# A change to a kernel

A Trainium2 kernel in raw Bass. Each change is traced through the code before it is run; then its result is given, and at the end why.

## The inputs

From the reference program:

~~~python
kernel_name = 'mk_decoder_postln_d1_seqx_r4_02fa18'
~~~

The reference program's inputs, by name, type and shape:

~~~text
x: float32 [32, 256, 256]
ctx_1024: float32 [32, 77, 256]
L0_attn_qkv_w: float32 [48, 256]
L0_attn_qkv_b: float32 [48]
L0_attn_proj_w: float32 [256, 256]
L0_attn_proj_b: float32 [256]
L0_ffn_bn_gamma: float32 [256]
L0_ffn_bn_beta: float32 [256]
L0_ffn_w_q: float32 [2048, 256]
L0_ffn_keys_p: float32 [8, 64, 2, 128]
L0_ffn_down: float32 [16384, 256]
L0_ffn_up: float32 [16384, 256]
~~~

## The kernel

This version passes the check below. Parts that the changes do not touch are left out, as marked.

~~~python
from contextlib import ExitStack
import concourse.bass as bass
from concourse import mybir
F32 = mybir.dt.float32
I32 = mybir.dt.int32
U32 = mybir.dt.uint32
ALU = mybir.AluOpType
ACT = mybir.ActivationFunctionType
AX = mybir.AxisListType
P = 128
BIG = 1e30
TINY = 1e-30
EPS = 1e-5
def decoder_layer(nc, x, xT, ctx_rows_d, ctx_cols_d, wqkvT_d, bqkv_d, projT_d, projb_d, gamma_d, beta_d, wq_d,
                  keysT_d, table_d, out_d):
    NB, S2, C = ctx_rows_d.shape
    T = x.shape[0] // NB
    NT = T // P
    CC = C // P
    HS = wqkvT_d.shape[1] // 3
    NHEAD = C // HS
    TILES = x.shape[0] // P
    KD, NPH, NK = keysT_d.shape
    NH = NPH // 2
    K = 8
    NE, W2 = table_d.shape
    NG = 4
    RG = (S2 + NG - 1) // NG
    RP = NG * RG
    W = T + 1
    SLOTS = 4
    assert NB == P // NG and C == T == 2 * P and W2 == 2 * C and NK == 64 and KD == P and NH == 2 * SLOTS
    ctx = ExitStack()
    with ctx:
        def sb(name, shape, dt=F32):
            return ctx.enter_context(nc.sbuf_tensor(name, shape, dt))
        def sem(name):
            return ctx.enter_context(nc.semaphore(name))
        x1_d = nc.dram_tensor("x1_scratch", (x.shape[0], C), F32, kind="Internal").ap()
        x2_d = nc.dram_tensor("x2_scratch", (x.shape[0], C), F32, kind="Internal").ap()
        dist_d = nc.dram_tensor("dist_scratch", (NB, RP * T), F32, kind="Internal").ap()
        bank = [ctx.enter_context(nc.psum_tensor(f"bank{i}", [P, 512], F32)) for i in range(8)]
        ident = sb("ident", [P, P])
# ... lines 44 to 46 left out
        causal = sb("causal", [P, NT, P])
        ones = sb("ones", [P, RP])
        fold = sb("fold", [P, NB])
        wqk = sb("wqk", [P, CC, 48])
        wv = sb("wv", [P, CC, HS])
        bias_qk = sb("bias_qk", [48, 1])
        bias_v = sb("bias_v", [P, HS])
        proj = sb("proj", [HS + 1, C])
        gamma = sb("gamma", [P, CC])
        beta = sb("beta", [P, CC])
# ... lines 57 to 62 left out
        bn_shift = sb("bn_shift", [P, CC])
        bn_tmp = sb("bn_tmp", [P, CC])
        eps_col = sb("eps_col", [P, 1])
        w_in = sem("w_in")
        wq_in = sem("wq_in")
        ctx_in = [sem(f"ctx_in{i}") for i in range(NB // 8)]
        consts = sem("consts")
# ... lines 70 to 74 left out
        xT_in = [sem(f"xT_in{i}") for i in range(2)]
        qkv_mm = sem("qkv_mm")
        qk_ready = sem("qk_ready")
        v_ready = sem("v_ready")
        wei_mm = sem("wei_mm")
        weid_ready = sem("weid_ready")
        weio_ready = sem("weio_ready")
# ... lines 82 to 117 left out
        pool_rests, dve_rests, act_rests = sem("pool_rests"), sem("dve_rests"), sem("act_rests")
        x2_in = [sem(f"x2_in{i}") for i in range(2)]
        x2c_ready = sem("x2c_ready")
        xT_mm = sem("xT_mm")
        xn_ready = sem("xn_ready")
        score_mm = sem("score_mm")
# ... lines 124 to 132 left out
        sum3_done = sem("sum3_done")
# ... lines 134 to 137 left out
        def rest(eng, spare):
            eng.sem_inc(spare, 1)
        def later(b, n):
            return not (isinstance(b, int) and b < n)
        def pipeline(eng, stages, peel, total=NB):
            def step(i, par):
                for stage, lag in stages:
                    if lag is None:
                        stage()
                        continue
                    b = i - lag
                    if not isinstance(b, int) or 0 <= b < total:
                        stage(b, (par + lag) % 2)
            for i in range(peel):
                step(i, i % 2)
            with eng.Fori(peel // 2, total // 2) as j:
                for par in range(2):
                    step(2 * j + par, par)
            for i in range(total, total + max(lag or 0 for _, lag in stages)):
                step(i, i % 2)
        def dmas(b, par):
            return 8 * (b - par) + 16
        with ExitStack() as st:
            def sa(name, shape, dt=F32):
                return st.enter_context(nc.sbuf_tensor(name, shape, dt))
# ... lines 163 to 166 left out
            xT_sb = sa("xT_sb", [P, 2, CC, T])
            qT = sa("qT", [HS, 2, T])
            kT = sa("kT", [HS, 2, T])
            v_sb = sa("v_sb", [P, 2, NT, HS])
            weiT = sa("weiT", [P, 2, 3, P])
            headT = sa("headT", [HS + 1, 2, T])
            y1 = sa("y1", [P, 2, NT, C])
# ... lines 174 to 180 left out
            x1sum = sa("x1sum", [P, 2, T])
            dist_sb = sa("dist_sb", [RP, 2, T])
            sq_scr = sa("sq_scr", [RP, 8, C])
            ps_qk, ps_v = bank[0][0:48, 0:T], bank[6][:, 0:NT * HS].rearrange("p (t d) -> p t d", t=NT)
            ps_wei = bank[1][:, 0:3 * P].rearrange("p (k t) -> p k t", k=3)
            ps_head = bank[2][0:HS, 0:T]
            ps_attn = bank[3][:, :].rearrange("p (t c) -> p t c", t=NT)
# ... lines 188 to 194 left out
            def _(sp):
                def one(ap, b):
                    return ap[bass.ds(b, 1)].rearrange("a p t c -> (a p) t c")
                def load_xT(b, par):
                    if isinstance(b, int) and b == 1:
                        for dst, src in ((projT[:, :], projT_d), (proj[HS:HS + 1, :], projb_d),
                                         (gamma[:, :], gamma_d), (beta[:, :], beta_d)):
                            sp.dma_start(dst, src).then_inc(p_in, 16)
                    if isinstance(b, int) and 2 <= b < 2 + NB // 8:
                        if b == 2:
                            sp.wait_ge(consts, 6)
                        some = slice(8 * (b - 2), 8 * (b - 1))
                        sp.dma_start(ctx_rows[0:S2, some, :], ctx_rows_d[some].rearrange("b s c -> s b c"))\
                            .then_inc(ctx_in[b - 2], 16)
                        sp.dma_start(ctx_cols[:, :, some, :],
                                     ctx_cols_d[:, some].rearrange("(k p) b s -> p k b s", k=CC))\
                            .then_inc(ctx_in[b - 2], 16)
                    if later(b, 2):
                        sp.wait_ge(qkv_mm, b - 1)
                    sp.dma_start(xT_sb[:, par], one(xTb, b)).then_inc(xT_in[par], 16)
                def load_x(b, par):
                    if later(b, 2):
                        sp.wait_ge(sum_done, b - 1)
                    sp.dma_start(x_sb[:, par], one(xb, b)).then_inc(x_in[par], 16)
                def store_x1(b, par):
                    sp.wait_ge(x1_ready, b + 1)
                    sp.dma_start(one(x1b, b), x1_sb[:, par]).then_inc(x1_out[par], 16)
                def store_dist(b, par):
                    sp.wait_ge(root_ready, b + 1)
                    sp.dma_start(dist_d[bass.ds(b, 1)].rearrange("a (i j) -> (a i) j", i=RP),
                                 dist_sb[:, par]).then_inc(dist_out[par], 16)
                for dst, src in ((wqk[:, :, 0:HS], wqkvT_d[:, 0:HS].rearrange("(k p) d -> p k d", k=CC)),
                                 (wqk[:, :, 32:32 + HS], wqkvT_d[:, HS:2 * HS].rearrange("(k p) d -> p k d", k=CC)),
                                 (wv[:, :, :], wqkvT_d[:, 2 * HS:].rearrange("(k p) d -> p k d", k=CC)),
                                 (bias_qk[0:HS, :], bqkv_d[0:HS]), (bias_qk[32:32 + HS, :], bqkv_d[HS:2 * HS]),
                                 (bias_v[:, :], bqkv_d[2 * HS:].rearrange("d a -> a d").to_broadcast([P, HS]))):
                    sp.dma_start(dst, src).then_inc(w_in, 16)
                pipeline(sp, [(load_xT, 0), (load_x, 5), (store_x1, 7), (store_dist, 10)], 12)
                for par in range(2):
                    sp.wait_ge(x1_out[par], 16 * NB // 2)
                    sp.wait_ge(dist_out[par], 16 * NB // 2)
            @block.gpsimd
            def _(pool):
                pool.memset(wqk[:, :, HS:32], 0.0)
                pool.memset(ones[:, :], 1.0)
                pool.memset(headT[:, :, :], 1.0)
                pool.memset(ctxm2[:, :, :, :], 0.0)
                pool.memset(eps_col[:, :], EPS)
                pool.memset(ident[:, :], 0.0)
                pool.memset(causal[:, :, :], 1.0)
                pool.iota(iota_i[:, :], [[1, T]], base=0, channel_multiplier=0)
                pool.drain()
                pool.affine_select(out=ident[:, :], in_=ident[:, :], compare_op=ALU.not_equal, fill=1.0, base=0,
                                   pattern=[[-1, P]], channel_multiplier=1)
                pool.affine_select(out=causal[:, :, :], in_=causal[:, :, :], compare_op=ALU.is_ge, fill=0.0,
                                   base=0, pattern=[[0, NT], [1, P]], channel_multiplier=-1)
                pool.drain()
                pool.memset(ctx_rows[64:RP, :, :], 0.0)
                pool.drain()
                pool.nop().then_inc(consts, 6)
                def squares(b, par):
                    pool.wait_ge(x1T_ready, b + 1)
                    pool.tensor_tensor(x1sq[:, :, :], x1T[:, par], x1T[:, par], ALU.mult)
                    pool.drain()
                    if later(b, 2):
                        pool.wait_ge(dist_mm, b - 1)
                    pool.tensor_tensor(x1sum[:, par, :], x1sq[:, 0, :], x1sq[:, 1, :], ALU.add).then_inc(sq_ready, 1)
                    pool.drain()
                pipeline(pool, [(squares, 0)], 2)
            @block.tensor
            def _(pe):
                def qkv(b, par):
                    pe.wait_ge(xT_in[par], dmas(b, par))
                    if later(b, 1):
                        pe.wait_ge(qk_ready, b)
                        pe.wait_ge(v_ready, b)
                    for c in range(CC):
                        pe.matmul(ps_qk, wqk[:, c, :], xT_sb[:, par, c, :], start=(c == 0), stop=(c == CC - 1))
                    for t in range(NT):
                        for c in range(CC):
                            mm = pe.matmul(ps_v[:, t, :], xT_sb[:, par, c, t * P:(t + 1) * P], wv[:, c, :],
                                           start=(c == 0), stop=(c == CC - 1))
                    mm.then_inc(qkv_mm, 1)
                def wei(b, par):
                    pe.wait_ge(qk_ready, b + 1)
                    if later(b, 1):
                        pe.wait_ge(weio_ready, b)
                    pe.matmul(ps_wei[:, 0, :], kT[:, par, P:T], qT[:, par, P:T], start=True, stop=True)
                    pe.matmul(ps_wei[:, 1:3, :].rearrange("p k t -> p (k t)"), kT[:, par, 0:P], qT[:, par, :],
                              start=True, stop=True).then_inc(wei_mm, 1)
                def head(b, par):
                    pe.wait_ge(v_ready, b + 1)
                    pe.wait_ge(weid_ready, b + 1)
                    pe.wait_ge(weio_ready, b + 1)
# ... lines 289 to 304 left out
                def turn_x1(b, par):
# ... lines 306 to 308 left out
                    for c in range(CC):
                        for t in range(NT):
                            mm = pe.transpose(ps_x1T[:, c, t * P:(t + 1) * P], x1_sb[:, par, t, c * P:(c + 1) * P],
                                              ident[:, :])
                    mm.then_inc(x1T_mm, 1)
                def dist(b, par):
                    pe.wait_ge(ctxm2_ready, b + 1)
                    pe.wait_ge(x1T_ready, b + 1)
# ... lines 317 to 320 left out
                    pe.wait_ge(sq_ready, b + 1)
                    pe.matmul(ps_dist, ones[:, :], x1sum[:, par, :], start=False, stop=True).then_inc(dist_mm, 1)
                pe.wait_ge(consts, 6)
                pe.wait_ge(w_in, 16 * 6)
                pipeline(pe, [(qkv, 0), (wei, 1), (head, 2), (attn, 3), (turn_x1, 6), (dist, 7)], 10)
            @block.scalar
            def _(act):
                def qk(b, par):
                    act.wait_ge(qkv_mm, b + 1)
                    if later(b, 2):
                        act.wait_ge(wei_mm, b - 1)
                    act.activation(qT[:, par, :], ps_qk[0:HS, :], ACT.Identity, bias=bias_qk[0:HS, :])
                    act.activation(kT[:, par, :], ps_qk[32:32 + HS, :], ACT.Identity, bias=bias_qk[32:32 + HS, :])\
                        .then_inc(qk_ready, 1)
                def wei_off(b, par):
                    act.wait_ge(weid_ready, b + 1)
                    act.wait_ge(wei_mm, b + 1)
                    if later(b, 2):
                        act.wait_ge(head_mm, b - 1)
                    act.activation(weiT[:, par, 2, :], ps_wei[:, 2, :], ACT.Copy).then_inc(weio_ready, 1)
                def x1_cols(b, par):
                    act.wait_ge(x1T_mm, b + 1)
                    if later(b, 2):
                        act.wait_ge(dist_mm, b - 1)
                        act.wait_ge(sq_ready, b - 1)
                    act.activation(x1T[:, par], ps_x1T[:, :, :], ACT.Copy).then_inc(x1T_ready, 1)
                def ctx_scale(b, par):
                    if not later(b, 1):
                        for part in ctx_in:
                            act.wait_ge(part, 32)
                    if later(b, 2):
                        act.wait_ge(dist_mm, b - 1)
                    rest(act, act_rests)
                    act.activation(ctxm2[:, par, :, 0:S2],
                                   ctx_cols[:, :, bass.ds(b, 1), :].rearrange("p k a s -> p k (a s)"),
                                   ACT.Copy, scale=-2.0).then_inc(ctxm2_ready, 1)
                def head(b, par):
                    act.wait_ge(head_mm, b + 1)
                    if later(b, 2):
                        act.wait_ge(attn_mm, b - 1)
                    act.activation(headT[0:HS, par, :], ps_head, ACT.Copy).then_inc(head_ready, 1)
                def std(b, par):
                    act.wait_ge(var_ready, b + 1)
                    act.activation(sd1[:, par, :], mv1[:, par, :, 1], ACT.Sqrt, bias=eps_col[:, :])\
                        .then_inc(std_ready, 1)
                def root(b, par):
                    act.wait_ge(dist_ready, b + 1)
                    act.activation(dist_sb[:, par, :], dist_sb[:, par, :], ACT.Sqrt).then_inc(root_ready, 1)
                act.wait_ge(consts, 6)
                act.wait_ge(w_in, 96)
                pipeline(act, [(root, 9), (qk, 0), (head, 2), (std, 4), (wei_off, 1), (ctx_scale, 6), (x1_cols, 6)], 12)
            @block.vector
            def _(dve):
                def v(b, par):
                    dve.wait_ge(qkv_mm, b + 1)
                    if later(b, 2):
                        dve.wait_ge(head_mm, b - 1)
                    dve.tensor_tensor(v_sb[:, par], ps_v, bias_v[:, None, :].to_broadcast([P, NT, HS]), ALU.add)\
                        .then_inc(v_ready, 1)
                def wei_diag(b, par):
                    dve.wait_ge(wei_mm, b + 1)
                    if later(b, 2):
                        dve.wait_ge(head_mm, b - 1)
                    dve.tensor_tensor(weiT[:, par, 0:2, :], ps_wei[:, 0:2, :], causal[:, :, :], ALU.mult)\
                        .then_inc(weid_ready, 1)
                def dist(b, par):
                    dve.wait_ge(dist_mm, b + 1)
                    if later(b, 2):
# ... lines 389 to 391 left out
                def residual(b, par):
                    dve.wait_ge(attn_mm, b + 1)
                    dve.wait_ge(x_in[par], dmas(b, par))
                    dve.tensor_tensor(y1[:, par], ps_attn, x_sb[:, par], ALU.add).then_inc(sum_done, 1)
                def recip(b, par):
                    dve.wait_ge(std_ready, b + 1)
                    dve.reciprocal(rs1[:, par, :], sd1[:, par, :])
                def settle():
                    dve.drain()
                def stats(b, par):
                    for t in range(NT):
                        dve.bn_stats(out=st1[:, par, t, :], in_=y1[:, par, t, :])
                def aggr(b, par):
                    for t in range(NT):
                        last = dve.bn_aggr(out=mv1[:, par, t, :], in_=st1[:, par, t, :])
                    last.then_inc(var_ready, 1)
# ... lines 408 to 415 left out
                def norms(b, par):
                    if isinstance(b, int) and b < NB // 8:
                        dve.wait_ge(ctx_in[b], 32)
                        for k in range(8 * b, 8 * b + 8):
                            dve.tensor_tensor_reduce(out=sq_scr[:, k % 8, :], in0=ctx_rows[:, k, :],
                                                     in1=ctx_rows[:, k, :], scale=1.0, scalar=0.0, op0=ALU.mult,
                                                     op1=ALU.add, accum_out=ctx_norm[:, k:k + 1])
                def setup(b, par):
                    if not later(b, 1):
                        dve.wait_ge(p_in, 64)
                        dve.tensor_reduce(proj[0:HS, :], projT[:, :].rearrange("d (c h) -> d c h", h=NHEAD), AX.X,
                                          ALU.add).then_inc(setup_v, 1)
                        dve.tensor_copy(iota[:, :], iota_i[:, :])
                        dve.tensor_copy(iota8[:, :], iota_i[:, 0:K])
                        dve.tensor_reduce(fold[:, :], ident[:, :].rearrange("p (g b) -> p b g", g=NG), AX.X, ALU.add)
                dve.wait_ge(consts, 6)
                dve.wait_ge(w_in, 96)
                pipeline(dve, [(residual, 4), (recip, 5), (v, 0), (wei_diag, 1), (setup, 1), (settle, None), (norms, 4),
                               (stats, 4), (dist, 8), (scale, 5), (settle, None), (aggr, 4)], 10)
        with ExitStack() as st:
            def sw(name, shape, dt=F32):
                return st.enter_context(nc.sbuf_tensor(name, shape, dt))
# ... lines 438 to 467 left out
            def _(sp):
                for g in range(NG):
                    sp.dma_start(cost[NB * g:NB * (g + 1), :], dist_d[:, RG * T * g:RG * T * (g + 1)])\
                        .then_inc(cost_in[g], 16)
                sp.dma_start(keysT[:, :, :], keysT_d).then_inc(wq_in, 16)
                sp.dma_start(wq_rows[:, :, :], wq_d.rearrange("(g d) c -> d g c", g=NPH)).then_inc(wq_in, 16)
                def one(ap, b):
                    return ap[bass.ds(b, 1)].rearrange("a p t c -> (a p) t c")
                def load(b, par):
                    if later(b, 2):
                        sp.wait_ge(sum2_done, b - 1)
                    sp.dma_start(x1_sb[:, par], one(x1b, b)).then_inc(x1_in[par], 16)
                def store(b, par):
                    sp.wait_ge(x2_ready, b + 1)
                    sp.dma_start(one(x2b, b), x2_sb[:, par]).then_inc(x2_out[par], 16)
                pipeline(sp, [(load, 0), (store, 3)], 6)
                for par in range(2):
                    sp.wait_ge(x2_out[par], 16 * NB // 2)
            @block.gpsimd
            def _(pool):
                pool.memset(acc[:, :], BIG)
                pool.drain()
                pool.memset(acc[0:NB, 0:1], 0.0)
                pool.memset(best[:, :], BIG)
                pool.memset(lo_hi[:, :, :], 0.0)
                pool.memset(path[:, :], 0.0)
                pool.drain()
                pool.nop().then_inc(table_init, 1)
            @block.scalar
            def _(act):
                act.wait_ge(keymap_mm, 1)
                for i in range(4):
                    kc = act.activation(keymap[:, i // 2, (i % 2) * 512:(i % 2 + 1) * 512], ps_key[i][:, :], ACT.Copy)
                kc.then_inc(keymap_done, 1)
                act.wait_ge(bounds_mm, 1)
                act.activation(bounds[:, :, :], ps_bounds, ACT.Copy).then_inc(bounds_ready, 1)
                def std(b, par):
                    act.wait_ge(var2_ready, b + 1)
                    act.activation(sd2[:, par, :], mv2[:, par, :, 1], ACT.Sqrt, bias=eps_col[:, :])\
                        .then_inc(std2_ready, 1)
                def norm(b, par):
                    act.wait_ge(shift2_ready, b + 1)
                    if later(b, 2):
                        act.wait_ge(x2_out[par], dmas(b, par) - 16)
                        act.wait_ge(x2T_mm, b - 1)
                    for t in range(NT):
                        last = act.activation(x2_sb[:, par, t, :], y2[:, par, t, :], ACT.Identity,
                                              scale=rs2[:, par, t:t + 1], bias=nb2[:, par, t:t + 1])
                    last.then_inc(x2_ready, 1)
                pipeline(act, [(norm, 3), (std, 2)], 6)
                act.wait_ge(bnvar_ready, 1)
                act.activation(bn_tmp[:, :], bn_mv[:, :, 1], ACT.Sqrt, bias=eps_col[:, :]).then_inc(bnstd_ready, 1)
            @block.tensor
            def _(pe):
                pe.wait_ge(wq_in, 32)
                for c in range(CC):
                    for g in range(NPH):
                        mm = pe.matmul(ps_key[2 * c + g // NH][:, (g % NH) * NK:(g % NH + 1) * NK],
                                       wq_rows[:, g, c * P:(c + 1) * P], keysT[:, g, :], start=True, stop=True)
                mm.then_inc(keymap_mm, 1)
                pe.wait_ge(path_done, 1)
                for a in range(2):
                    mm = pe.matmul(ps_bounds[:, a, :], lo_hi[:, a, :], fold[:, :], start=True, stop=True)
                mm.then_inc(bounds_mm, 1)
                def warp(b, par):
                    pe.wait_ge(mask_ready, b + 1)
                    if later(b, 2):
                        pe.wait_ge(sum2_done, b - 1)
                    for t in range(NT):
                        mm = pe.matmul(ps_warp[par][:, t, :], mask[:, par, t * P:(t + 1) * P],
                                       ctx_rows[0:S2, bass.ds(b, 1), :].rearrange("s a c -> s (a c)"),
                                       start=True, stop=True)
                    mm.then_inc(warp_mm, 1)
                def turn(b, par):
                    pe.wait_ge(x2_ready, b + 1)
                    if later(b, 2):
                        pe.wait_ge(bn_done, b - 1)
                    for c in range(CC):
                        for t in range(NT):
                            mm = pe.transpose(ps_x2T[par][:, c, t * P:(t + 1) * P],
                                              x2_sb[:, par, t, c * P:(c + 1) * P], ident[:, :])
                    mm.then_inc(x2T_mm, 1)
                pe.wait_ge(keymap_done, 1)
                pipeline(pe, [(turn, 4), (warp, 1)], 6)
            @block.vector
            def _(dve):
                dve.wait_ge(table_init, 1)
                for g in range(NG):
# ... lines 556 to 558 left out
                    if g:
                        dve.tensor_copy(acc[q, 0:W], acc[NB * (g - 1):NB * g, RG * W:(RG + 1) * W])
                        dve.drain()
                    def row(r):
                        dve.tensor_tensor(best[q, bass.ds(r * T, T)], acc[q, bass.ds(r * W + 1, T)],
                                          acc[q, bass.ds(r * W, T)], ALU.min)
                        dve.drain()
                        dve.tensor_tensor_scan(acc[q, bass.ds(r * W + W + 1, T)], best[q, bass.ds(r * T, T)],
                                               cost[q, bass.ds(r * T, T)], BIG, ALU.min, ALU.add)
                        dve.drain()
                    U = 10
                    if rows // U > 1:
                        with dve.Fori(0, rows // U) as i:
                            for u in range(U):
                                row(i * U + u)
                    for r in range(rows // U * U if rows // U > 1 else 0, rows):
                        row(r)
                best3 = best[:, :].rearrange("p (r t) -> p r t", t=T)
                left3 = is_left[:, :].rearrange("p (r t) -> p r t", t=T)
                entry3 = entry[:, :].rearrange("p (r t) -> p r t", t=T)
# ... lines 579 to 588 left out
                dve.drain()
                dve.tensor_copy(best3[:, :, 0:1], entry3[:, :, 0:1])
                dve.tensor_tensor(best3[:, :, 1:T], entry3[:, :, 1:T], entry3[:, :, 0:T - 1], ALU.subtract)
                def climb(q, r, par):
                    dve.scalar_tensor_tensor(out=picked[q, par, :], in0=iota[q, :], scalar=path[q, bass.ds(r + 1, 1)],
                                             in1=best[q, bass.ds(r * T, T)], op0=ALU.is_le, op1=ALU.mult,
                                             accum_out=path[q, bass.ds(r, 1)])
                    dve.drain()
                for g in range(NG - 1, -1, -1):
# ... lines 598 to 601 left out
                        dve.tensor_copy(path[q, RG:RG + 1], path[NB * (g + 1):NB * (g + 2), 0:1])
                    dve.drain()
                    U = 10
                    if rows // U > 1:
                        with dve.Fori(0, rows // U) as j:
                            for u in range(U):
                                climb(q, j * -U + (rows - 1 - u), u % 2)
                    for r in range(rows - 1 - (rows // U * U if rows // U > 1 else 0), -1, -1):
                        climb(q, r, r % 2)
                for g in range(NG):
                    q, rows = slice(NB * g, NB * (g + 1)), min(RG, S2 - RG * g)
                    for a in range(2):
# ... lines 614 to 617 left out
                def masks_above(b, par):
                    dve.tensor_scalar(above[:, par, :], iota[0:S2, :], bounds[0:S2, 0, bass.ds(b, 1)], None, ALU.is_ge)
# ... lines 620 to 631 left out
                def stats(b, par):
                    for t in range(NT):
                        dve.bn_stats(out=st2[:, par, t, :], in_=y2[:, par, t, :])
# ... lines 635 to 638 left out
                def recip(b, par):
                    dve.wait_ge(std2_ready, b + 1)
                    dve.reciprocal(rs2[:, par, :], sd2[:, par, :])
# ... lines 642 to 651 left out
                def settle():
                    dve.drain()
# ... lines 654 to 667 left out
        with ExitStack() as st:
            def se(name, shape, dt=F32):
                return st.enter_context(nc.sbuf_tensor(name, shape, dt))
            HK = NH * K
            x2_sb = se("x2_tile", [P, 2, C])
            xnT = se("xnT", [P, CC, P])
            top = se("top", [P, 2, NH, K])
            top_i = se("top_i", [P, 2, NH, K], U32)
# ... lines 676 to 700 left out
            ROUTE_AT = 3
# ... lines 702 to 710 left out
            @block.sync
            def _(sp):
                def load(n, par):
                    if not (isinstance(n, int) and n < 2):
                        sp.wait_ge(sum3_done, n - 1)
                        sp.wait_ge(xT_mm, n - 1)
                        sp.wait_ge(x2c_ready, n - 1)
                    sp.dma_start(x2_sb[:, par], x2t[bass.ds(n, 1)].rearrange("a p c -> (a p) c"))\
                        .then_inc(x2_in[par], 16)
                def store(n, par):
                    sp.wait_ge(y_ready, n + 1)
                    sp.dma_start(outt[bass.ds(n, 1)].rearrange("a p c -> (a p) c"), yo[:, par])\
                        .then_inc(y_out[par], 16)
                load(0, 0)
                def step(n, par):
                    if not (isinstance(n, int) and n < 1):
                        pass
                    if not (isinstance(n, int) and n == TILES - 1):
                        load(n + 1, 1 - par)
                    if not (isinstance(n, int) and n < 1):
                        store(n - 1, 1 - par)
                tiles(sp, step)
                store(TILES - 1, 1)
                for par in range(2):
                    sp.wait_ge(y_out[par], 16 * TILES // 2)
            @block.gpsimd
            def _(pool):
                def step(n, par):
                    pool.wait_ge(idx_ready, n + 1)
                    for h in range(NH):
                        if not (isinstance(n, int) and n * NH + h < SLOTS):
                            pool.wait_ge(chunk_done, n * NH + (h + 1 - SLOTS))
                        rest(pool, pool_rests)
                        for k in range(K):
                            e = h * K + k
                            pool.indirect_dma_start(
                                out=rows[:, h % SLOTS, k, :], out_offset=None, in_=table_d,
                                in_offset=bass.IndirectOffsetOnAxis(ap=idx[:, par, e:e + 1], axis=0),
                            ).then_inc(gathered[h % SLOTS], 16)
                tiles(pool, step)
            @block.tensor
            def _(pe):
                def route(n, par):
                    pe.wait_ge(x2_in[par], 8 * (n - par) + 16)
                    if not (isinstance(n, int) and n < 1):
                        pe.wait_ge(xn_ready, n)
                    for c in range(CC):
                        mm = pe.transpose(ps_xT[:, c, :], x2_sb[:, par, c * P:(c + 1) * P], ident[:, :])
                    mm.then_inc(xT_mm, 1)
                    pe.wait_ge(xn_ready, n + 1)
                    if not (isinstance(n, int) and n < 1):
                        pe.wait_ge(scores_read, n)
                    for s in range(2):
                        for c in range(CC):
                            mm = pe.matmul(ps_score[s][:, :], xnT[:, c, :], keymap[:, c, s * 512:(s + 1) * 512],
                                           start=(c == 0), stop=(c == CC - 1))
                    mm.then_inc(score_mm, 1)
                def step(n, par):
                    for h in range(NH):
                        if h == 1 and not (isinstance(n, int) and n == TILES - 1):
                            route(n + 1, 1 - par)
                        pe.wait_ge(diag_ready, n * NH + (h + 1))
                        if h == 0 and not (isinstance(n, int) and n < 2):
                            pe.wait_ge(sum3_done, n - 1)
                        for k in range(K):
                            mm = pe.matmul(ps_out[par], diag[:, h % 2, k, :], rows[:, h % SLOTS, k, C:W2],
                                           start=(h == 0 and k == 0), stop=(h == NH - 1 and k == K - 1))
                        mm.then_inc(chunk_done, 1)
                route(0, 0)
                tiles(pe, step)
            @block.scalar
            def _(act):
                def route(n, par):
                    act.wait_ge(x2_in[par], 8 * (n - par) + 16)
                    if not (isinstance(n, int) and n < 2):
                        act.wait_ge(hid_ready, NH * (n - 1))
                    act.activation(ps_x2[par], x2_sb[:, par], ACT.Copy).then_inc(x2c_ready, 1)
                    act.wait_ge(xT_mm, n + 1)
                    if not (isinstance(n, int) and n < 1):
                        act.wait_ge(score_mm, n)
                    for c in range(CC):
                        last = act.activation(xnT[:, c, :], ps_xT[:, c, :], ACT.Identity, scale=bn_scale[:, c:c + 1],
                                              bias=bn_shift[:, c:c + 1])
                    last.then_inc(xn_ready, 1)
                def gates(n, par):
                    act.wait_ge(idx_ready, n + 1)
                    if not (isinstance(n, int) and n < 2):
                        act.wait_ge(coef_ready, NH * (n - 1))
                    act.activation(gate[:, par, :], sel[:, :, :].rearrange("p h k -> p (h k)"), ACT.Sigmoid)\
                        .then_inc(gate_ready, 1)
                def gelu(n, par, h):
                    act.wait_ge(hid_ready, n * NH + (h + 1))
                    act.activation(gel[:, par, h * K:(h + 1) * K], hid[:, par, h * K:(h + 1) * K], ACT.Gelu)\
                        .then_inc(gelu_ready, 1)
                def diags(n, par, h):
                    act.wait_ge(coef_ready, n * NH + (h + 1))
                    if not (isinstance(n, int) and n * NH + h < 2):
                        act.wait_ge(chunk_done, n * NH + (h - 1))
                    for k in range(K):
                        last = act.activation(diag[:, h % 2, k, :], ident[:, :], ACT.Copy,
                                              scale=coef[:, par, h * K + k:h * K + k + 1])
                    last.then_inc(diag_ready, 1)
                def std(n, par):
                    act.wait_ge(var3_ready, n + 1)
                    act.activation(sd3[:, :], mv3[:, 1:2], ACT.Sqrt, bias=eps_col[:, :]).then_inc(std3_ready, 1)
                act.wait_ge(norm_ready, 1)
                route(0, 0)
                gates(0, 0)
                def step(n, par):
                    more = not (isinstance(n, int) and n == TILES - 1)
                    for h in range(NH):
                        gelu(n, par, h)
                        diags(n, par, h)
                        if h == 1:
                            if not (isinstance(n, int) and n < 1):
                                std(n - 1, 1 - par)
                            if more:
                                route(n + 1, 1 - par)
                        if h == ROUTE_AT and more:
                            gates(n + 1, 1 - par)
                tiles(act, step)
                std(TILES - 1, 1)
            @block.vector
            def _(dve):
                def route(n, par):
                    dve.wait_ge(score_mm, n + 1)
                    if not (isinstance(n, int) and n < 1):
                        dve.wait_ge(gate_ready, n)
                    rest(dve, dve_rests)
                    def score(p, h):
                        return ps_score[p][:, h * NK:(h + 1) * NK]
                    for p in range(2):
                        for h in range(NH):
                            dve.max(out=top[:, p, h, :], in_=score(p, h))
                    dve.drain()
                    for p in range(2):
# ... lines 847 to 904 left out
                def step(n, par):
                    old = not (isinstance(n, int) and n < 1)
                    more = not (isinstance(n, int) and n == TILES - 1)
                    dve.wait_ge(x2c_ready, n + 1)
                    dve.wait_ge(gate_ready, n + 1)
                    for h in range(NH):
                        hidden(n, par, h)
                        coefs(n, par, h)
                        if h == 0 and old:
                            norm(n - 1, 1 - par)
                        if h == 2 and old:
                            scale(n - 1, 1 - par)
                        if h == ROUTE_AT and more:
                            route(n + 1, 1 - par)
# ... lines 919 to 921 left out
def kernel(x, ctx_1024, L0_attn_qkv_w, L0_attn_qkv_b, L0_attn_proj_w, L0_attn_proj_b, L0_ffn_bn_gamma,
# ... lines 923 to 927 left out
    B, T, C = x.shape
# ... lines 929 to 950 left out
    for name, v in ins.items():
        arrays[f"in_{name}"] = v
        args.append(nc.dram_tensor(f"in_{name}", v.shape, mybir.dt.from_np(v.dtype), kind="ExternalInput").ap())
    args.append(nc.dram_tensor("out_y", (B * T, C), mybir.dt.float32, kind="ExternalOutput").ap())
# ... lines 955 to 958 left out
~~~

## The check

Each version is built for the chip and then run in the instruction-level simulator with its race detector on. The run must end, and the outputs must be finite and agree with the reference within bounds. A version can fail by a data race, a semaphore race, a deadlock, NaN or inf, wrong values, a read of memory that it has not written, or a refusal by the build. The simulator fills memory that was never written with NaN and refuses most reads of bytes that still belong to an earlier tile.

## Change 1, to the kernel above

~~~diff
--- before.py
+++ after.py
@@ -47,10 +47,9 @@
         causal = sb("causal", [P, NT, P])
         ones = sb("ones", [P, RP])
         fold = sb("fold", [P, NB])
-        wqk = sb("wqk", [P, CC, 48])
-        wv = sb("wv", [P, CC, HS])
-        bias_qk = sb("bias_qk", [48, 1])
-        bias_v = sb("bias_v", [P, HS])
+        GAP = 32
+        wqkv = sb("wqkv", [P, CC, 2 * GAP + HS])
+        bias = sb("bias", [2 * GAP + HS, 1])
         proj = sb("proj", [HS + 1, C])
         gamma = sb("gamma", [P, CC])
         beta = sb("beta", [P, CC])
@@ -63,6 +62,7 @@
         bn_shift = sb("bn_shift", [P, CC])
         bn_tmp = sb("bn_tmp", [P, CC])
         eps_col = sb("eps_col", [P, 1])
+        x2_tile = sb("x2_tile", [P, 2, C])
         w_in = sem("w_in")
         wq_in = sem("wq_in")
         ctx_in = [sem(f"ctx_in{i}") for i in range(NB // 8)]
@@ -75,6 +75,8 @@
         xT_in = [sem(f"xT_in{i}") for i in range(2)]
         qkv_mm = sem("qkv_mm")
         qk_ready = sem("qk_ready")
+        vT_ready = sem("vT_ready")
+        v_mm = sem("v_mm")
         v_ready = sem("v_ready")
         wei_mm = sem("wei_mm")
         weid_ready = sem("weid_ready")
@@ -167,6 +169,7 @@
             xT_sb = sa("xT_sb", [P, 2, CC, T])
             qT = sa("qT", [HS, 2, T])
             kT = sa("kT", [HS, 2, T])
+            vT = sa("vT", [HS, 2, T])
             v_sb = sa("v_sb", [P, 2, NT, HS])
             weiT = sa("weiT", [P, 2, 3, P])
             headT = sa("headT", [HS + 1, 2, T])
@@ -181,7 +184,7 @@
             x1sum = sa("x1sum", [P, 2, T])
             dist_sb = sa("dist_sb", [RP, 2, T])
             sq_scr = sa("sq_scr", [RP, 8, C])
-            ps_qk, ps_v = bank[0][0:48, 0:T], bank[6][:, 0:NT * HS].rearrange("p (t d) -> p t d", t=NT)
+            ps_qkv, ps_v = bank[0][0:2 * GAP + HS, 0:T], bank[6][:, 0:NT * HS].rearrange("p (t d) -> p t d", t=NT)
             ps_wei = bank[1][:, 0:3 * P].rearrange("p (k t) -> p k t", k=3)
             ps_head = bank[2][0:HS, 0:T]
             ps_attn = bank[3][:, :].rearrange("p (t c) -> p t c", t=NT)
@@ -223,19 +226,19 @@
                     sp.wait_ge(root_ready, b + 1)
                     sp.dma_start(dist_d[bass.ds(b, 1)].rearrange("a (i j) -> (a i) j", i=RP),
                                  dist_sb[:, par]).then_inc(dist_out[par], 16)
-                for dst, src in ((wqk[:, :, 0:HS], wqkvT_d[:, 0:HS].rearrange("(k p) d -> p k d", k=CC)),
-                                 (wqk[:, :, 32:32 + HS], wqkvT_d[:, HS:2 * HS].rearrange("(k p) d -> p k d", k=CC)),
-                                 (wv[:, :, :], wqkvT_d[:, 2 * HS:].rearrange("(k p) d -> p k d", k=CC)),
-                                 (bias_qk[0:HS, :], bqkv_d[0:HS]), (bias_qk[32:32 + HS, :], bqkv_d[HS:2 * HS]),
-                                 (bias_v[:, :], bqkv_d[2 * HS:].rearrange("d a -> a d").to_broadcast([P, HS]))):
-                    sp.dma_start(dst, src).then_inc(w_in, 16)
+                for part in range(3):
+                    of = slice(HS * part, HS * (part + 1))
+                    at = slice(GAP * part, GAP * part + HS)
+                    sp.dma_start(wqkv[:, :, at], wqkvT_d[:, of].rearrange("(k p) d -> p k d", k=CC)).then_inc(w_in, 16)
+                    sp.dma_start(bias[at, :], bqkv_d[of]).then_inc(w_in, 16)
                 pipeline(sp, [(load_xT, 0), (load_x, 5), (store_x1, 7), (store_dist, 10)], 12)
                 for par in range(2):
                     sp.wait_ge(x1_out[par], 16 * NB // 2)
                     sp.wait_ge(dist_out[par], 16 * NB // 2)
             @block.gpsimd
             def _(pool):
-                pool.memset(wqk[:, :, HS:32], 0.0)
+                pool.memset(wqkv[:, :, HS:GAP], 0.0)
+                pool.memset(wqkv[:, :, GAP + HS:2 * GAP], 0.0)
                 pool.memset(ones[:, :], 1.0)
                 pool.memset(headT[:, :, :], 1.0)
                 pool.memset(ctxm2[:, :, :, :], 0.0)
@@ -266,15 +269,18 @@
                 def qkv(b, par):
                     pe.wait_ge(xT_in[par], dmas(b, par))
                     if later(b, 1):
-                        pe.wait_ge(qk_ready, b)
+                        pe.wait_ge(vT_ready, b)
+                    for c in range(CC):
+                        mm = pe.matmul(ps_qkv, wqkv[:, c, :], xT_sb[:, par, c, :], start=(c == 0), stop=(c == CC - 1))
+                    mm.then_inc(qkv_mm, 1)
+                def turn_v(b, par):
+                    pe.wait_ge(vT_ready, b + 1)
+                    if later(b, 1):
                         pe.wait_ge(v_ready, b)
-                    for c in range(CC):
-                        pe.matmul(ps_qk, wqk[:, c, :], xT_sb[:, par, c, :], start=(c == 0), stop=(c == CC - 1))
                     for t in range(NT):
-                        for c in range(CC):
-                            mm = pe.matmul(ps_v[:, t, :], xT_sb[:, par, c, t * P:(t + 1) * P], wv[:, c, :],
-                                           start=(c == 0), stop=(c == CC - 1))
-                    mm.then_inc(qkv_mm, 1)
+                        mm = pe.matmul(ps_v[:, t, :], vT[:, par, t * P:(t + 1) * P], ident[0:HS, 0:HS],
+                                       start=True, stop=True)
+                    mm.then_inc(v_mm, 1)
                 def wei(b, par):
                     pe.wait_ge(qk_ready, b + 1)
                     if later(b, 1):
@@ -322,16 +328,20 @@
                     pe.matmul(ps_dist, ones[:, :], x1sum[:, par, :], start=False, stop=True).then_inc(dist_mm, 1)
                 pe.wait_ge(consts, 6)
                 pe.wait_ge(w_in, 16 * 6)
-                pipeline(pe, [(qkv, 0), (wei, 1), (head, 2), (attn, 3), (turn_x1, 6), (dist, 7)], 10)
+                pipeline(pe, [(head, 2), (qkv, 0), (wei, 1), (turn_v, 1), (attn, 3), (turn_x1, 6), (dist, 7)], 10)
             @block.scalar
             def _(act):
-                def qk(b, par):
+                def qkv(b, par):
                     act.wait_ge(qkv_mm, b + 1)
                     if later(b, 2):
                         act.wait_ge(wei_mm, b - 1)
-                    act.activation(qT[:, par, :], ps_qk[0:HS, :], ACT.Identity, bias=bias_qk[0:HS, :])
-                    act.activation(kT[:, par, :], ps_qk[32:32 + HS, :], ACT.Identity, bias=bias_qk[32:32 + HS, :])\
+                    act.activation(qT[:, par, :], ps_qkv[0:HS, :], ACT.Identity, bias=bias[0:HS, :])
+                    act.activation(kT[:, par, :], ps_qkv[GAP:GAP + HS, :], ACT.Identity, bias=bias[GAP:GAP + HS, :])\
                         .then_inc(qk_ready, 1)
+                    if later(b, 2):
+                        act.wait_ge(v_mm, b - 1)
+                    act.activation(vT[:, par, :], ps_qkv[2 * GAP:, :], ACT.Identity, bias=bias[2 * GAP:, :])\
+                        .then_inc(vT_ready, 1)
                 def wei_off(b, par):
                     act.wait_ge(weid_ready, b + 1)
                     act.wait_ge(wei_mm, b + 1)
@@ -367,16 +377,15 @@
                     act.wait_ge(dist_ready, b + 1)
                     act.activation(dist_sb[:, par, :], dist_sb[:, par, :], ACT.Sqrt).then_inc(root_ready, 1)
                 act.wait_ge(consts, 6)
-                act.wait_ge(w_in, 96)
-                pipeline(act, [(root, 9), (qk, 0), (head, 2), (std, 4), (wei_off, 1), (ctx_scale, 6), (x1_cols, 6)], 12)
+                act.wait_ge(w_in, 16 * 6)
+                pipeline(act, [(root, 9), (qkv, 0), (head, 2), (std, 4), (wei_off, 1), (ctx_scale, 6), (x1_cols, 6)], 12)
             @block.vector
             def _(dve):
                 def v(b, par):
-                    dve.wait_ge(qkv_mm, b + 1)
+                    dve.wait_ge(v_mm, b + 1)
                     if later(b, 2):
                         dve.wait_ge(head_mm, b - 1)
-                    dve.tensor_tensor(v_sb[:, par], ps_v, bias_v[:, None, :].to_broadcast([P, NT, HS]), ALU.add)\
-                        .then_inc(v_ready, 1)
+                    dve.tensor_copy(v_sb[:, par], ps_v).then_inc(v_ready, 1)
                 def wei_diag(b, par):
                     dve.wait_ge(wei_mm, b + 1)
                     if later(b, 2):
@@ -429,8 +438,7 @@
                         dve.tensor_copy(iota8[:, :], iota_i[:, 0:K])
                         dve.tensor_reduce(fold[:, :], ident[:, :].rearrange("p (g b) -> p b g", g=NG), AX.X, ALU.add)
                 dve.wait_ge(consts, 6)
-                dve.wait_ge(w_in, 96)
-                pipeline(dve, [(residual, 4), (recip, 5), (v, 0), (wei_diag, 1), (setup, 1), (settle, None), (norms, 4),
+                pipeline(dve, [(residual, 4), (recip, 5), (wei_diag, 1), (v, 1), (setup, 1), (settle, None), (norms, 4),
                                (stats, 4), (dist, 8), (scale, 5), (settle, None), (aggr, 4)], 10)
         with ExitStack() as st:
             def sw(name, shape, dt=F32):
@@ -481,14 +489,21 @@
                     sp.wait_ge(x2_ready, b + 1)
                     sp.dma_start(one(x2b, b), x2_sb[:, par]).then_inc(x2_out[par], 16)
                 pipeline(sp, [(load, 0), (store, 3)], 6)
+                for n in range(2):
+                    sp.dma_start(x2_tile[:, n], x2_d[n * P:(n + 1) * P]).then_inc(x2_in[n], 16)
                 for par in range(2):
                     sp.wait_ge(x2_out[par], 16 * NB // 2)
             @block.gpsimd
             def _(pool):
-                pool.memset(acc[:, :], BIG)
+                pool.memset(acc3[:, :, 0:1], BIG)
+                pool.memset(acc[0:NB, 1:W], BIG)
                 pool.drain()
                 pool.memset(acc[0:NB, 0:1], 0.0)
-                pool.memset(best[:, :], BIG)
+                pool.drain()
+                short = S2 - RG * (NG - 1)
+                pool.memset(acc3[P - NB:P, short + 1:, 1:W], BIG)
+                pool.memset(best[P - NB:P, short * T:], BIG)
+                pool.drain()
                 pool.memset(lo_hi[:, :, :], 0.0)
                 pool.memset(path[:, :], 0.0)
                 pool.drain()
@@ -559,20 +574,21 @@
                     if g:
                         dve.tensor_copy(acc[q, 0:W], acc[NB * (g - 1):NB * g, RG * W:(RG + 1) * W])
                         dve.drain()
-                    def row(r):
-                        dve.tensor_tensor(best[q, bass.ds(r * T, T)], acc[q, bass.ds(r * W + 1, T)],
-                                          acc[q, bass.ds(r * W, T)], ALU.min)
+                    def row(w, t):
+                        dve.tensor_tensor(best[q, bass.ds(t, T)], acc[q, bass.ds(w + 1, T)], acc[q, bass.ds(w, T)], ALU.min)
                         dve.drain()
-                        dve.tensor_tensor_scan(acc[q, bass.ds(r * W + W + 1, T)], best[q, bass.ds(r * T, T)],
-                                               cost[q, bass.ds(r * T, T)], BIG, ALU.min, ALU.add)
+                        dve.tensor_tensor_scan(acc[q, bass.ds(w + W + 1, T)], best[q, bass.ds(t, T)],
+                                               cost[q, bass.ds(t, T)], BIG, ALU.min, ALU.add)
                         dve.drain()
                     U = 10
-                    if rows // U > 1:
-                        with dve.Fori(0, rows // U) as i:
+                    looped = rows // U * U if rows >= 2 * U else 0
+                    if looped:
+                        with dve.Fori(0, looped // U) as i:
+                            w, t = i * (U * W), i * (U * T)
                             for u in range(U):
-                                row(i * U + u)
-                    for r in range(rows // U * U if rows // U > 1 else 0, rows):
-                        row(r)
+                                row(w + u * W, t + u * T)
+                    for r in range(looped, rows):
+                        row(r * W, r * T)
                 best3 = best[:, :].rearrange("p (r t) -> p r t", t=T)
                 left3 = is_left[:, :].rearrange("p (r t) -> p r t", t=T)
                 entry3 = entry[:, :].rearrange("p (r t) -> p r t", t=T)
@@ -589,9 +605,9 @@
                 dve.drain()
                 dve.tensor_copy(best3[:, :, 0:1], entry3[:, :, 0:1])
                 dve.tensor_tensor(best3[:, :, 1:T], entry3[:, :, 1:T], entry3[:, :, 0:T - 1], ALU.subtract)
-                def climb(q, r, par):
+                def climb(q, r, t, par):
                     dve.scalar_tensor_tensor(out=picked[q, par, :], in0=iota[q, :], scalar=path[q, bass.ds(r + 1, 1)],
-                                             in1=best[q, bass.ds(r * T, T)], op0=ALU.is_le, op1=ALU.mult,
+                                             in1=best[q, bass.ds(t, T)], op0=ALU.is_le, op1=ALU.mult,
                                              accum_out=path[q, bass.ds(r, 1)])
                     dve.drain()
                 for g in range(NG - 1, -1, -1):
@@ -602,12 +618,14 @@
                         dve.tensor_copy(path[q, RG:RG + 1], path[NB * (g + 1):NB * (g + 2), 0:1])
                     dve.drain()
                     U = 10
-                    if rows // U > 1:
-                        with dve.Fori(0, rows // U) as j:
+                    looped = rows // U * U if rows >= 2 * U else 0
+                    if looped:
+                        with dve.Fori(0, looped // U) as j:
+                            r, t = j * -U, j * (-U * T)
                             for u in range(U):
-                                climb(q, j * -U + (rows - 1 - u), u % 2)
-                    for r in range(rows - 1 - (rows // U * U if rows // U > 1 else 0), -1, -1):
-                        climb(q, r, r % 2)
+                                climb(q, r + (rows - 1 - u), t + (rows - 1 - u) * T, u % 2)
+                    for r in range(rows - looped - 1, -1, -1):
+                        climb(q, r, r * T, r % 2)
                 for g in range(NG):
                     q, rows = slice(NB * g, NB * (g + 1)), min(RG, S2 - RG * g)
                     for a in range(2):
@@ -669,7 +687,7 @@
             def se(name, shape, dt=F32):
                 return st.enter_context(nc.sbuf_tensor(name, shape, dt))
             HK = NH * K
-            x2_sb = se("x2_tile", [P, 2, C])
+            x2_sb = x2_tile
             xnT = se("xnT", [P, CC, P])
             top = se("top", [P, 2, NH, K])
             top_i = se("top_i", [P, 2, NH, K], U32)
@@ -711,21 +729,17 @@
             @block.sync
             def _(sp):
                 def load(n, par):
-                    if not (isinstance(n, int) and n < 2):
-                        sp.wait_ge(sum3_done, n - 1)
-                        sp.wait_ge(xT_mm, n - 1)
-                        sp.wait_ge(x2c_ready, n - 1)
+                    sp.wait_ge(sum3_done, n - 1)
+                    sp.wait_ge(xT_mm, n - 1)
+                    sp.wait_ge(x2c_ready, n - 1)
                     sp.dma_start(x2_sb[:, par], x2t[bass.ds(n, 1)].rearrange("a p c -> (a p) c"))\
                         .then_inc(x2_in[par], 16)
                 def store(n, par):
                     sp.wait_ge(y_ready, n + 1)
                     sp.dma_start(outt[bass.ds(n, 1)].rearrange("a p c -> (a p) c"), yo[:, par])\
                         .then_inc(y_out[par], 16)
-                load(0, 0)
                 def step(n, par):
-                    if not (isinstance(n, int) and n < 1):
-                        pass
-                    if not (isinstance(n, int) and n == TILES - 1):
+                    if later(n, 1) and not (isinstance(n, int) and n == TILES - 1):
                         load(n + 1, 1 - par)
                     if not (isinstance(n, int) and n < 1):
                         store(n - 1, 1 - par)
@@ -764,7 +778,7 @@
                         for c in range(CC):
                             mm = pe.matmul(ps_score[s][:, :], xnT[:, c, :], keymap[:, c, s * 512:(s + 1) * 512],
                                            start=(c == 0), stop=(c == CC - 1))
-                    mm.then_inc(score_mm, 1)
+                        mm.then_inc(score_mm, 1)
                 def step(n, par):
                     for h in range(NH):
                         if h == 1 and not (isinstance(n, int) and n == TILES - 1):
@@ -787,7 +801,7 @@
                     act.activation(ps_x2[par], x2_sb[:, par], ACT.Copy).then_inc(x2c_ready, 1)
                     act.wait_ge(xT_mm, n + 1)
                     if not (isinstance(n, int) and n < 1):
-                        act.wait_ge(score_mm, n)
+                        act.wait_ge(score_mm, 2 * n)
                     for c in range(CC):
                         last = act.activation(xnT[:, c, :], ps_xT[:, c, :], ACT.Identity, scale=bn_scale[:, c:c + 1],
                                               bias=bn_shift[:, c:c + 1])
@@ -833,13 +847,13 @@
             @block.vector
             def _(dve):
                 def route(n, par):
-                    dve.wait_ge(score_mm, n + 1)
                     if not (isinstance(n, int) and n < 1):
                         dve.wait_ge(gate_ready, n)
-                    rest(dve, dve_rests)
                     def score(p, h):
                         return ps_score[p][:, h * NK:(h + 1) * NK]
                     for p in range(2):
+                        dve.wait_ge(score_mm, n * 2 + (p + 1))
+                        rest(dve, dve_rests)
                         for h in range(NH):
                             dve.max(out=top[:, p, h, :], in_=score(p, h))
                     dve.drain()
~~~

### Trace

**1. Inventory.**
- Persistent tensors: `wqk`, `wv`, `bias_qk`, `bias_v` become `wqkv` [P, CC, 80] and `bias` [80, 1] (48 = 32 + HS, so HS = 16). `x2_tile` becomes persistent.
- New semaphores `vT_ready`, `v_mm`; new buffer `vT`; `ps_qkv` covers partitions 0:80 of bank 0.
- Weight loads: a loop of three parts, two DMAs each. Pool zeroes two gaps.
- PE: `qkv` is one accumulation group; `turn_v` writes bank 6; `head` moves first.
- ScalarE: `qkv` adds `vT`. VectorE: `v` is a copy at lag 1, and the `w_in` wait is gone.
- Middle phase: `x2_tile` prefetch, smaller memsets, rewritten indices in `row` and `climb`.
- Last phase: early loads removed, `score_mm` counts two per route, and `rest` runs twice.

**2. Weights.** `at` is 0:16, 32:48, 64:80; `of` is 0:16, 16:32, 32:48. The memsets cover 16:32 and 48:64, so all 80 columns are written with no overlap. Six DMAs give 96, which PE and ScalarE both await, and PE also awaits `consts`. `bias` rows 16:32 and 48:64 stay unwritten, but reads take only 0:16, 32:48 and 64:80. VectorE formerly needed `w_in` for `bias_v` only; its printed `setup` reads `projT` behind `p_in`.

**3. Is the new arithmetic right and legal?** `ps_qkv` is [80, 256] fp32, 1024 bytes of one bank, started by c=0 and stopped by c=1. ScalarE reads partitions 64:80 with bias at 64:80 and writes `vT` at 0:16. `turn_v` has stationary `vT[:, par, ...]` [16, 128] and moving `ident[0:16, 0:16]`, so the output is [128, 16] = v, bias included. The Trainium skill's PSUM page says a starting matmul clears written-bits, not data. The two starting matmuls of `turn_v` use disjoint columns and neither accumulates, so t=0 survives t=1.

**4. Reuse of buffers.**
- Bank 0: `qkv(b)` waits `vT_ready >= b`. That increment sits on the third ScalarE read, behind q and k in a strict FIFO engine, so all three reads precede the overwrite.
- `vT`: `qkv(b)` on ScalarE waits `v_mm >= b - 1`, meaning `turn_v(b-2)`, the last reader of that half.
- `qT`, `kT`: `wei_mm >= b - 1` as before.
- Bank 6: `turn_v(b)` waits `v_ready >= b`, the copy of b-1. The copy waits `v_mm >= b + 1`.
- `v_sb`: `head_mm >= b - 1` covers `head(b-2)`.
- `xT_sb`: `load_xT` waits `qkv_mm >= b - 1`. The only remaining readers are the two matmuls ahead of that increment, since v no longer reads `xT_sb`.

Each pair has a wait.

**5. Can the reordered pipelines deadlock?** i=0: PE `qkv(0)` needs only its load, then ScalarE produces `vT_ready` 1. i=1: PE `qkv(1)` waits 1, `wei(0)` waits `qk_ready` 1, `turn_v(0)` waits `vT_ready` 1. VectorE then runs `wei_diag(0)` and `v(0)`; ScalarE runs `wei_off(0)`. i=2: `head(0)` waits `v_ready`, `weid_ready`, `weio_ready` >= 1, all from trip 1.

Middle, i=12: PE `head(10)` needs values of 11.
- `v(10)` and `wei_diag(10)` belong to VectorE trip 11.
- `wei_off(10)` belongs to ScalarE trip 11, where it follows `qkv(11)`, `head(9)` and `std(7)`.
- `std(7)` needs `aggr(7)`, at the end of VectorE trip 11. That trip needs `wei(10)` and `turn_v(10)` from PE trip 11, which themselves need `vT_ready` 11 and `v_ready` 10, from trip 10.

No edge returns to PE trip 12. Last, i=32: `head(30)`, `wei(31)`, `turn_v(31)` find `vT_ready` 32 from trip 31; at i=33 `head(31)` runs. The tail of VectorE reaches v(31) at i=32. The hidden waits of `head`, `attn`, `turn_x1` and `scale` are not guessed at; their visible lags leave slack.

**6. Does the `x2_d` prefetch race its store?** It is issued before the final `x2_out` waits, which looks unsafe, since issue order does not order DMAs. Rows 0:256 all belong to b=0, because T=256. `norm(2)` waits `x2_out[0] >= dmas(2, 0) - 16` = 16. Only store(0) can have supplied it, as store(2) waits `x2_ready >= 3`, which follows `norm(2)`. SP itself passes that wait in store(2), well before the prefetch. Thus store(0) has landed. No earlier phase touches `x2_tile`, and the last phase awaits `x2_in` 16 for n=0 and n=1.

**7. Removed loads.** `step(0)` loads nothing; `step(1)` calls `load(2, 0)`, waiting for 1 on `sum3_done`, `xT_mm` and `x2c_ready`, which releases half 0. Route 2 waits 8*2+16 = 32 on `x2_in[0]`: prefetch plus one load. n=3 on the odd half also needs 8*2+16 = 32. `tiles` is partly unseen, but a symbolic n was already treated as late.

**8. Are smaller memsets enough?** Column 0 of every `acc` row is BIG; group 0 row 0 has 1:W BIG and then cell 0 zero, after a drain. Groups above copy row 0 whole from the previous group's row RG. Scans fill rows 1..RG in groups 0 to 2 and 1..short in group 3; the memset fills `short + 1:`. `best` rows 0..short-1 are computed and the rest set. These regions start at partition 96, and drains precede `table_init`. The slice would be empty if S2 = RP, but the padding memset `ctx_rows[64:RP]` and SP's `consts` wait before `ctx_rows[0:S2]` point to S2 < RP. `acc3` is bound in a left-out line; whether it stands outside VectorE's function cannot be seen.

**9. Index rewrites.** For i=1, u=3: w = 13W and t = 13T, as before. `acc` writes begin at 14W+1. In `climb`, j=1, u=0 gives r = rows - 11 and t = (rows - 11)T. `looped` equals the former limit, so the tails match and the last r is 0.

**10. Scores.** Route n brings `score_mm` to 2n+1, then 2n+2. VectorE waits exactly those before reading each `ps_score[p]`; each is a full 512-column bank, so PE writing s=1 while p=0 is read touches another bank. ScalarE awaits 2n before replacing `xnT`: both groups of route n-1. PE still waits `scores_read >= n`. `dve_rests` gains an increment, with no printed waiter.

**11. Space.** The early and middle phases gain about 2 KiB. The totals cannot be formed because declarations are left out.

**12. Weighing.** The riskiest access is the early read of `x2_d`, closed by `act.wait_ge(x2_out[par], dmas(b, par) - 16)` chained through `x2_ready`. No visible fault remains. Residual risks are the unseen `acc3` binding and middle-phase space. The forecast is a pass.

Verdict before the run: it passes the check (chance of passing: 84 in 100).

### Result

The version passed the check.

## Why change 1 passed

A near version failed with a data race:

~~~text
RaceCondition: Serialization hazard (Pool instruction with Q7 core 0 writing SBUF partitions 96-111 then Pool instruction with Q7 core 6 writing SBUF partitions 96-111): the earlier instruction is Pool instruction #86 and engine Pool is only synchronized with Pool instructions through #83 when the current instruction issues; two Q7 cores both reading, or both writing, the same 16 SBUF partitions at the same time can corrupt data and hang the Pool engine (seen on trn2 hardware). Make the Pool engine wait for the earlier instruction's completion before it issues the current one.
Earlier instruction:
[cut]
~~~

From that version to this one:

~~~diff
--- before.py
+++ after.py
@@ -279,5 +279,6 @@
                         pe.wait_ge(v_ready, b)
                     for t in range(NT):
-                        mm = pe.transpose(ps_v[:, t, :], vT[:, par, t * P:(t + 1) * P], ident[0:HS, 0:HS])
+                        mm = pe.matmul(ps_v[:, t, :], vT[:, par, t * P:(t + 1) * P], ident[0:HS, 0:HS],
+                                       start=True, stop=True)
                     mm.then_inc(v_mm, 1)
                 def wei(b, par):
@@ -499,7 +500,9 @@
                 pool.drain()
                 pool.memset(acc[0:NB, 0:1], 0.0)
+                pool.drain()
                 short = S2 - RG * (NG - 1)
                 pool.memset(acc3[P - NB:P, short + 1:, 1:W], BIG)
                 pool.memset(best[P - NB:P, short * T:], BIG)
+                pool.drain()
                 pool.memset(lo_hi[:, :, :], 0.0)
                 pool.memset(path[:, :], 0.0)
~~~

The place most likely to break is the Pool start-up of the middle phase. The smaller fills `pool.memset(acc3[P - NB:P, short + 1:, 1:W], BIG)` and `pool.memset(best[P - NB:P, short * T:], BIG)` start at partition 96. The deciding rule comes from the message: two Q7 cores must not both write the same 16 partitions unordered. Cores are counted from the operand's start, so core 0 writes partitions 96-111 in those fills. In `pool.memset(lo_hi[:, :, :], 0.0)`, which starts at 0, core 6 writes them. The buffers differ, but the partitions are the same.

The near version had no drain between these fills and `lo_hi`. Its message names core 0, then core 6, on 96-111, with Pool synchronized only through #83 while the earlier instruction is #86. That is likely the `best` fill followed by `lo_hi`; the pair's text is cut. The `pool.drain()` after the `best` fill orders them.

The drain added before `short` separates `acc[0:NB, 0:1]`, on partitions 0 to 31, from fills on 96 to 127. By the same count it is not needed for this hazard; no run with only one of the drains is shown. The same diff also turns the transpose in `turn_v` into a matmul, which is on TensorE and has no part in this Pool hazard. In this start-up the kernel before the change had only `acc[0:NB, 0:1]` as a visibly partial fill, where cores 0 and 1 keep the partitions they have at start 0.

On a chip. No chip run of this version is shown, and a pass in the simulator leaves that open.

The trace in hindsight. The forecast was right, but the deciding risk was passed over. Step 8 came nearest: "These regions start at partition 96, and drains precede `table_init`". It checked coverage and the final signal, never which Q7 cores share 96-111 with the `lo_hi` fill.

Step 11 is false: "The early and middle phases gain about 2 KiB". Per partition, `x2_tile` adds 2048 bytes, `vT` 2048, `wqkv` 128 net, and dropping `bias_v` saves 64. The early phase gains 4160 bytes; the middle gains 2112.

Steps 5, 7, 8 and 11 rested partly on left-out lines. The result settles the doubts over the `acc3` binding and the space.

To carry over. When a full-height Pool fill is split into fills that start at a higher partition, count the Q7 cores from each operand's start, and check for a drain before the next Pool instruction in which another core writes the same 16 partitions, even in a different buffer.
